# A change to a kernel

A Trainium2 kernel in Tile for eight cores. Each change is traced through the code before it is run; then its result is given, and at the end why.

## The inputs

From the reference program:

~~~python
kernel_name = 'mk_decoder_postln_d1_seqx_r4_25ef60'
~~~

The reference program's inputs, by name, type and shape, before any split over the cores:

~~~text
x: bfloat16 [32, 256, 256]
ctx_1024: bfloat16 [32, 256, 256]
L0_attn_W_in: bfloat16 [1024, 256]
L0_attn_b_in: bfloat16 [1024]
L0_attn_conv_w: bfloat16 [512, 1, 3]
L0_attn_conv_b: bfloat16 [512]
L0_attn_W_x: bfloat16 [96, 512]
L0_attn_W_dt: bfloat16 [512, 64]
L0_attn_b_dt: bfloat16 [512]
L0_attn_A_log: bfloat16 [512, 16]
L0_attn_W_out: bfloat16 [256, 512]
L0_attn_b_out: bfloat16 [256]
L0_xattn_w_q: bfloat16 [256, 256]
L0_xattn_b_q: bfloat16 [256]
L0_xattn_w_k: bfloat16 [256, 256]
L0_xattn_b_k: bfloat16 [256]
L0_xattn_w_v: bfloat16 [256, 256]
L0_xattn_b_v: bfloat16 [256]
L0_xattn_w_o: bfloat16 [256, 256]
L0_xattn_b_o: bfloat16 [256]
L0_ffn_w1: bfloat16 [8, 256, 704]
L0_ffn_w3: bfloat16 [8, 256, 704]
L0_ffn_w2: bfloat16 [8, 704, 256]
~~~

## The kernel

This version passes the check below. Parts that the changes do not touch are left out, as marked.

~~~python
import numpy as np
import ml_dtypes
import concourse.bass as bass
from concourse import mybir
from concourse.replica_groups import PhysicalAddress, get_dma_mask_from_physical, logical_to_physical_core_id
F32 = mybir.dt.float32
BF = mybir.dt.bfloat16
F16 = mybir.dt.float16
AF = mybir.ActivationFunctionType
OP = mybir.AluOpType
AX = mybir.AxisListType
PSUM = bass.MemoryType.PSUM
NBLK = 8
NMAC = 4
# ... lines 15 to 18 left out
def _constants():
    ident = np.eye(128, dtype=np.float32)
# ... lines 21 to 30 left out
    for k in range(2):
        i2[:, k, k * 128:(k + 1) * 128] = 2.0 * ident
# ... lines 33 to 35 left out
    allc = np.concatenate([ident, ones0, cm.reshape(128, -1), i2.reshape(128, -1), blk, hm], axis=1)
    return allc.astype(ml_dtypes.bfloat16)
def kernel(tc, ins, outs):
    nc = tc.nc
    V, S, G, T, SP = nc.vector, nc.scalar, nc.gpsimd, nc.tensor, nc.sync
    out = outs[0]
# ... lines 42 to 48 stand in the diff
        def pool(name, bufs=1, **kw):
            return es.enter_context(tc.tile_pool(name=name, bufs=bufs, **kw))
        P1 = pool("persist")
        big = pool("big", 2, space=PSUM)
        yps = pool("yps", 1, space=PSUM)
        mmp = pool("mmp", 3, space=PSUM)
        def mm():
            return mmp.tile([128, 512], F32, name="mm")
        FE = pool("fe", 8)
        FE2 = pool("fe2", 2)
        AB = pool("ab", 2)
        BCp = pool("bc", 3)
        cst = P1.tile([128, NCC], BF, name="cst")
        ident = cst[:, 0:128]
        E0 = cst[:, 128:640]
        cmask = cst[:, 640:896].rearrange("p (a b) -> p a b", a=2)
        I2 = cst[:, 896:1408].rearrange("p (a b) -> p a b", a=2)
        blkm = cst[:, 1408:1536]
        headm = cst[:, 1536:1540]
# ... lines 68 to 73 stand in the diff
        wbT = P1.tile([128, 8, 128], BF, name="wbT")
        wxT = P1.tile([128, 4, 96], BF, name="wxT")
        wdT = P1.tile([128, 4, 128], BF, name="wdT")
        woutT = P1.tile([128, 4, 256], BF, name="woutT")
        boutr = P1.tile([128, 256], BF, name="boutr")
        wqT = P1.tile([128, 3, 512], BF, name="wqT")
        woT = P1.tile([128, 2, 256], BF, name="woT")
        bor = P1.tile([128, 256], BF, name="bor")
        diagA = P1.tile([128, 4, NST, 128], BF, name="diagA")
        kT = P1.tile([128, 4, 1024], BF, name="kT")
        va = P1.tile([128, 8, 16, 17], BF, name="va")
        xp = P1.tile([128, NBLK, 128], BF, name="xp")
        mhalf = P1.tile([128, 2], F32, name="mhalf")
        eps = 1e-5
        mneg = P1.tile([128, 4, 128], BF, name="mneg")
        def ld(pool_, shape, name, eng, src, dst=None):
            t = pool_.tile(shape, BF, name=name)
            eng.dma_start(out=t[:] if dst is None else dst(t), in_=src)
            return t
        W = pool("work", 1)
        WS = pool("works", 1)
        late = ExitStack()
        P0 = P2 = late.enter_context(tc.tile_pool(name="setup", bufs=1))
        win = P0.tile([128, 8, 256], BF, name="win")
        SP.dma_start(out=win[:, 0:4], in_=ins["L0_attn_W_in"][0:512, :].rearrange("(p a) k -> p a k", a=4))
        cw = ld(P0, [128, 4, 3], "cw", S, ins["L0_attn_conv_w"][:, :, :].rearrange("(p a) o j -> p a (o j)", a=4))
        al = ld(P0, [128, 4, NST], "al", S, ins["L0_attn_A_log"][:, :].rearrange("(p a) n -> p a n", a=4))
# ... lines 101 to 107 stand in the diff
        bi = P0.tile([128, 2, 4], BF, name="bi")
        S.dma_start(out=bi[:], in_=ins["L0_attn_b_in"][:].rearrange("(h p a) -> p h a", h=2, a=4))
        SP.dma_start(out=win[:, 4:8], in_=ins["L0_attn_W_in"][512:1024, :].rearrange("(p a) k -> p a k", a=4))
        wxn = ld(P0, [96, 512], "wxn", S, ins["L0_attn_W_x"][:, :])
        wdn = P0.tile([128, 4, 128], BF, name="wdn")
        V.memset(wdn[:], 0.0)
        SP.dma_start(out=wdn[:, :, 0:64], in_=ins["L0_attn_W_dt"][:, :].rearrange("(p a) r -> p a r", a=4))
        SP.dma_start(out=wdn[:, :, 96:97], in_=ins["L0_attn_b_dt"][:].rearrange("(p a o) -> p a o", a=4, o=1))
        load_x(1, SP)
        load_x(2, SP)
        V.memset(xp[96:128], 0.0)
        V.memset(xp[96:97], 1.0)
        V.memset(xT[:, :, 0:2, :], 0.0)
        wbn = P0.tile([128, 8, 128], BF, name="wbn")
        V.memset(wbn[:], 0.0)
        G.memset(mhalf[:], -0.5)
        m10 = P1.tile([128, 1], F32, name="m10")
        G.memset(m10[:], -10.0)
        ev_i = [0]
        def evac(out_, in_, mul=None, eng=None):
            ev_i[0] += 1
            e = eng or ("V" if ev_i[0] % 2 else "S")
            if e == "V":
                if mul is None:
                    V.tensor_copy(out=out_, in_=in_)
                else:
                    V.tensor_scalar(out=out_, in0=in_, scalar1=mul, scalar2=None, op0=OP.mult)
            else:
                S.activation(out=out_, in_=in_, func=AF.Copy, scale=1.0 if mul is None else mul)
        def mmb(n=8):
            return mmp.tile([128, 8, 128], BF, name="mm")
        def xtrans(m):
            ps = mmb()
            for bp in range(2):
# ... lines 142 to 149 stand in the diff
        ea = P0.tile([128, 4, NST], F32, name="ea")
        S.activation(out=ea[:], in_=al[:], func=AF.Exp)
        cwf = P0.tile([128, 4, 3], F32, name="cwf")
        V.tensor_copy(out=cwf[:], in_=cw[:])
        wj = P0.tile([128, 3, 4, 256], BF, name="wj")
        for j in range(3):
            for a in range(4):
                V.tensor_scalar(out=wj[:, j, a, :], in0=win[:, a, :], scalar1=cwf[:, a, j:j + 1], scalar2=None, op0=OP.mult)
# ... lines 158 to 161 left out
        for k in range(2):
            V.tensor_copy(
                out=xT[:, k, 0:2, :].rearrange("p t (b c) -> p t b c", b=4)[:, :, :, 1:4],
                in_=xT[:, k, 64:66, :].rearrange("p t (b c) -> p t b c", b=4)[:, :, :, 0:3])
        for j in range(3):
            ps = mmb()
            for k in range(2):
                for a in range(4):
                    T.transpose(out=ps[:, k * 4 + a, :], in_=wj[:, j, a, k * 128:(k + 1) * 128], identity=ident)
            evac(wcT[:, j].rearrange("p k (a c) -> p (k a) c", a=4), ps[:], eng="SVS"[j])
        V.tensor_tensor(out=wbn[:, 0:4, 0:3], in0=cw[:], in1=bi[:, 0, :].unsqueeze(2).broadcast_to([128, 4, 3]), op=OP.mult)
        V.tensor_copy(out=wbn[:, 0:4, 3:4], in_=cb[:].unsqueeze(2))
        V.tensor_copy(out=wbn[:, 4:8, 3:4], in_=bi[:, 1, :].unsqueeze(2))
        ps = mmb()
        for a in range(8):
            T.transpose(out=ps[:, a, :], in_=wbn[:, a, :], identity=ident)
        evac(wbT[:], ps[:], eng="V")
        def more_weights():
            ps = mmb()
            for a in range(4):
                T.transpose(out=ps[:, a, 0:96], in_=wxn[:].rearrange("r (p a) -> r a p", a=4)[:, a, :], identity=ident[0:96, 0:96])
            V.tensor_scalar(out=wxT[:, :, 0:64], in0=ps[:, 0:4, 0:64], scalar1=0.5, scalar2=None, op0=OP.mult)
            V.tensor_scalar(out=wxT[:, :, 64:80], in0=ps[:, 0:4, 64:80], scalar1=0.25, scalar2=None, op0=OP.mult)
            V.tensor_scalar(out=wxT[:, :, 80:96], in0=ps[:, 0:4, 80:96], scalar1=0.5, scalar2=None, op0=OP.mult)
            ps = mmb()
            for a in range(4):
                T.transpose(out=ps[:, a, :], in_=wdn[:, a, :], identity=ident)
            evac(wdT[:], ps[:, 0:4, :], eng="S")
        def res_weights():
            ps = mmb()
            for k in range(2):
                for a in range(4):
                    T.transpose(out=ps[:, k * 4 + a, :], in_=win[:, 4 + a, k * 128:(k + 1) * 128], identity=ident)
            evac(wrT[:].rearrange("p k (a c) -> p (k a) c", a=4), ps[:], eng="S")
        def setup_attn():
            V.memset(wqT[:], 0.0)
            V.memset(va[:, :, :, 16:17], 1.0)
            V.memset(mneg[:], 0.0)
            V.memset(boutr[:], 0.0)
            V.memset(bor[:], 0.0)
            SP.dma_start(out=boutr[0:1, :], in_=ins["L0_attn_b_out"][:].unsqueeze(0))
            SP.dma_start(out=bor[0:1, :], in_=ins["L0_xattn_b_o"][:].unsqueeze(0))
            ctxn = ld(P2, [128, 8, 256], "ctxn", SP, ins["ctx_1024"][:, :, :].flatten_outer_dims().rearrange("(a p) k -> p a k", p=128))
            yield 1
            def load_qk(name, bname):
                w = P2.tile([128, 2, 384], BF, name="wn_" + name)
                V.memset(w[:, :, 256:384], 0.0)
                SP.dma_start(out=w[:, :, 0:256], in_=ins[name][:, :].rearrange("(e p) k -> p e k", e=2))
                SP.dma_start(out=w[:, :, 256:257], in_=ins[bname][:].rearrange("(e p o) -> p e o", e=2, o=1))
                return w
            def tr_qk(w, dst):
# ... lines 213 to 228 left out
            bvr = P2.tile([128, 256], BF, name="bvr")
# ... lines 230 to 249 left out
            for q, w in enumerate((wvn, wonn)):
                for k in range(2):
                    for e in range(2):
                        T.transpose(out=ps[:, q * 4 + k * 2 + e, :], in_=w[:, e, k * 128:(k + 1) * 128], identity=ident)
            yield 1
            evac(wvT[:].rearrange("p k (e c) -> p (k e) c", e=2), ps[:, 0:4, :], eng="S")
            evac(woT[:].rearrange("p k (e c) -> p (k e) c", e=2), ps[:, 4:8, :], eng="S")
            ps = mmb()
            for e in range(2):
                for a in range(4):
                    T.transpose(out=ps[:, a * 2 + e, :], in_=won[:, e, :].rearrange("e (p a) -> e a p", a=4)[:, a, :], identity=ident)
            yield 1
            evac(woutT[:].rearrange("p a (e c) -> p (a e) c", e=2), ps[:], mul=0.5, eng="S")
            for g in range(4):
                for hh in range(2):
                    ps = mm()
                    for k in range(2):
                        T.matmul(ps[:], lhsT=wkT[:, k, g * 128:(g + 1) * 128], rhs=ctxT[:, k, hh * 512:(hh + 1) * 512], start=(k == 0), stop=False)
                    T.matmul(ps[:], lhsT=wkT[:, 2, g * 128:(g + 1) * 128], rhs=E0, start=False, stop=True)
                    yield 1
                    evac(kT[:, g, hh * 512:(hh + 1) * 512], ps[:], eng="S")
            for a in range(0, 8, 2):
                ps = mm()
                for i in range(2):
# ... lines 274 to 276 left out
                    T.matmul(o, lhsT=E0[:, 0:128], rhs=bvr[:], start=False, stop=True)
                yield 1
                evac(va[:, a:a + 2, :, 0:16], ps[:].rearrange("p (a h i) -> p a h i", a=2, h=16), eng="S")
            yield from shift_check()
            late.close()
            FWb.append(es.enter_context(tc.tile_pool(name="ffw", bufs=4)))
            yield 4
            yield from load_experts(0)
        safe = []
        def shift_check():
            sc = P1.tile([1, 8], F32, name="sc")
            pk = mm()
            for gp in range(2):
                ksq = P2.tile([128, 2, 1024], BF, name="ksq", tag="ctxn")
                V.tensor_tensor(out=ksq[:], in0=kT[:, 2 * gp:2 * gp + 2, :], in1=kT[:, 2 * gp:2 * gp + 2, :], op=OP.mult)
                yield 1
                for g in range(2):
                    for kb in range(8):
                        i = (gp * 2 + g) * 8 + kb
                        T.matmul(pk[:, i * 4:(i + 1) * 4], lhsT=ksq[:, g, kb * 128:(kb + 1) * 128], rhs=headm, start=True, stop=True)
            yield 1
            km = P2.tile([128, 4, 4], F32, name="km")
            V.tensor_reduce(out=km[:], in_=pk[:, 0:128].rearrange("p (g b s) -> p g s b", g=4, s=4), axis=AX.X, op=OP.max)
            kmb = P2.tile([128, 4, 4], BF, name="kmb")
            V.tensor_copy(out=kmb[:], in_=km[:])
            g0 = mm()
            for g in range(4):
                for k in range(2):
                    w = wqT[:, k, g * 128:(g + 1) * 128]
                    T.matmul(g0[:, g * 128:(g + 1) * 128], lhsT=w, rhs=w, start=(k == 0), stop=(k == 1))
            yield 1
            gs = P2.tile([128, 4, 128], BF, name="gs", tag="wvn")
            V.tensor_tensor(out=gs[:], in0=g0[:].rearrange("p (g c) -> p g c", g=4), in1=blkm.unsqueeze(1).broadcast_to([128, 4, 128]), op=OP.mult)
            for it in range(2):
                g1 = mm()
# ... lines 312 to 314 left out
                gs = P2.tile([128, 4, 128], BF, name="gs", tag=("wonn", "wvn")[it])
                S.activation(out=gs[:].rearrange("p g c -> p (g c)"), in_=g1[:], func=(AF.Copy, AF.Square)[it])
                yield 1
            rw = P2.tile([128, 4], F32, name="rw")
# ... lines 319 to 325 stand in the diff
            T.matmul(pr[0:16, 0:128], lhsT=kmb[:].rearrange("p g s -> p (g s)"), rhs=ident, start=True, stop=True)
            for g in range(4):
                T.matmul(pr[0:1, 128 + g * 4:132 + g * 4], lhsT=rwb[:, g:g + 1], rhs=headm, start=True, stop=True)
            yield 3
            k16 = P2.tile([16, 1], F32, name="k16")
            V.tensor_reduce(out=k16[:], in_=pr[0:16, 0:128], axis=AX.X, op=OP.max)
            k16b = P2.tile([16, 1], BF, name="k16b")
            V.tensor_copy(out=k16b[:], in_=k16[:])
            yield 1
            T.matmul(pr[0:1, 160:176], lhsT=k16b[:], rhs=ident[0:16, 0:16], start=True, stop=True)
            yield 1
            kk = P2.tile([1, 16], F32, name="kk")
            V.tensor_copy(out=kk[:], in_=pr[0:1, 160:176])
            V.tensor_reduce(out=sc[:, 0:1], in_=kk[:], axis=AX.X, op=OP.max)
            for _ in range(3):
# ... lines 341 to 347 stand in the diff
            V.tensor_reduce(out=sc[:, 2:3], in_=bs[:], axis=AX.X, op=OP.max)
            ex = P2.tile([1, 3], F32, name="ex")
            V.memset(ex[:, 0:1], 0.5)
            V.memset(ex[:, 1:2], 1.0 / 16)
            V.memset(ex[:, 2:3], 0.5)
            yield 1
            G.tensor_tensor(out=sc[:, 3:6], in0=sc[:, 0:3], in1=ex[:], op=OP.pow)
            yield 2
            V.tensor_tensor(out=sc[:, 6:7], in0=sc[:, 3:4], in1=sc[:, 5:6], op=OP.mult)
            V.scalar_tensor_tensor(out=sc[:, 7:8], in0=sc[:, 4:5], scalar=16.07, in1=sc[:, 6:7], op0=OP.mult, op1=OP.add)
            fl = P1.tile([1, 1], mybir.dt.int32, name="fl")
            V.tensor_scalar(out=fl[:], in0=sc[:, 7:8], scalar1=4.0 * 76.0 / 1.01, scalar2=None, op0=OP.is_le)
            yield 2
            safe.append(nc.values_load(fl[0:1, 0:1], engines=[mybir.EngineType.PE, mybir.EngineType.DVE], min_val=0, max_val=1))
        FWb = []
        u2s, sr2s, dus, dels, bBs, bCs, ats, bts = {}, {}, {}, {}, {}, {}, {}, {}
        def front(blocks, first=False):
            n = len(blocks)
            rl = {}
            eg = FE2.tile([128, n, 512], BF, name="eg", bufs=1)
            for i, j in enumerate(blocks):
                hp = mm()
                cmi = 0 if j == 0 else 1
                for a in range(4):
                    o = hp[:, a * 128:(a + 1) * 128]
                    T.matmul(o, lhsT=wbT[:, a, :], rhs=cmask[:, cmi, :], start=True, stop=False)
                    for tap in range(3):
                        for k in range(2):
                            T.matmul(o, lhsT=wcT[:, tap, k, a * 128:(a + 1) * 128],
                                     rhs=xT[:, k, 8 * j + tap:8 * j + tap + 8, :].rearrange("p t c -> p (t c)"),
# ... lines 378 to 381 left out
                th = FE2.tile([128, 512], BF, name="th")
                S.activation(out=th[:], in_=hp[:], func=AF.Tanh, scale=0.5)
                yield 1
                u2 = FE.tile([128, 4, 128], BF, name="u2", bufs=7)
                V.scalar_tensor_tensor(out=u2[:].rearrange("p a c -> p (a c)"), in0=th[:], scalar=1.0, in1=hp[:], op0=OP.add, op1=OP.mult)
# ... lines 387 to 389 left out
                pp = mm()
# ... lines 391 to 393 left out
                evac(xp[0:96, j, :], pp[0:96, 0:128], eng="S")
                yield 1
                SP.dma_start(out=bcd[j].rearrange("h r c -> r h c"), in_=xp[64:96, j, :].rearrange("r (h c) -> r h c", h=2))
                dp = mm()
# ... lines 398 to 404 stand in the diff
                S.activation(out=eg[:, i, :], in_=ab[:], func=AF.Exp, scale=-1.0)
                u2s[j], rl[j] = u2, rr
                if not first:
                    yield 1
                    yield from front_res(j)
            S.activation(out=eg[:], in_=eg[:], func=AF.Ln, bias=1.0)
            yield 2 + n
            for i, j in enumerate(blocks):
                V.tensor_tensor(out=rl[j][:], in0=eg[:, i, :], in1=rl[j][:], op=OP.add)
                u2f = u2s[j][:].rearrange("p a c -> p (a c)")
                V.tensor_tensor(out=u2f, in0=rl[j][:], in1=u2f, op=OP.mult)
                dels[j], dus[j] = rl[j][:].rearrange("p (a c) -> p a c", a=4), u2s[j]
                yield 1
        def front_res(j):
            rp = mm()
            for a in range(4):
                o = rp[:, a * 128:(a + 1) * 128]
                T.matmul(o, lhsT=wbT[:, 4 + a, :], rhs=cmask[:, 1, :], start=True, stop=False)
                for k in range(2):
                    T.matmul(o, lhsT=wrT[:, k, a * 128:(a + 1) * 128],
                             rhs=xT[:, k, 2 + 8 * j:10 + 8 * j, :].rearrange("p t c -> p (t c)"),
                             start=False, stop=(k == 1))
            yield 2
            th = FE2.tile([128, 512], BF, name="th")
            S.activation(out=th[:], in_=rp[:], func=AF.Tanh, scale=0.5)
            yield 1
            sr2 = FE.tile([128, 4, 128], BF, name="sr2")
            V.scalar_tensor_tensor(out=sr2[:].rearrange("p a c -> p (a c)"), in0=th[:], scalar=1.0, in1=rp[:], op0=OP.add, op1=OP.mult)
            sr2s[j] = sr2
        y2Ts = {}
        def load_bc(jj):
# ... lines 436 to 438 left out
            for q, t in enumerate((bBs[jj], bCs[jj])):
                SP.dma_start(out=t[:].rearrange("p a b -> p (a b)"),
                             in_=bcd[j, hf, q * 16:q * 16 + 16].rearrange("a b -> (a b)").partition_broadcast(128))
        def prep_b(jj, a, eng=None):
            j, hf = jj // 2, jj % 2
            if a == 0:
                bts[jj] = AB.tile([128, 4, NST, 64], BF, name="bt", bufs=3)
            du = dus[j][:, a, hf * 64:(hf + 1) * 64]
            (eng or G).tensor_tensor(out=bts[jj][:, a], in0=du.unsqueeze(1).broadcast_to([128, NST, 64]), in1=bBs[jj][:], op=OP.mult)
        def prep_a(jj, a):
            j, hf = jj // 2, jj % 2
            if a == 0:
                ats[jj] = AB.tile([128, 4, NST, 64], F16, name="at")
            ps = big.tile([128, 2, 512], F32, name="big")
            for n in range(NST):
                T.matmul(ps[:, n // 8, (n % 8) * 64:(n % 8 + 1) * 64], lhsT=diagA[:, a, n, :], rhs=dels[j][:, a, hf * 64:(hf + 1) * 64], start=True, stop=True)
            S.activation(out=ats[jj][:, a].rearrange("p n c -> p (n c)"), in_=ps[:].rearrange("p a b -> p (a b)"), func=AF.Exp, scale=-1.0)
        def step(jj, t):
# ... lines 457 to 461 left out
            for ap in range(2):
                sl = slice(2 * ap, 2 * ap + 2)
                tmp = W.tile([128, 2, NST, 16], BF, name="tmp", bufs=2)
                V.tensor_tensor(out=tmp[:], in0=at[:, sl, :, t * 16:(t + 1) * 16], in1=hp[:, sl], op=OP.mult)
                tmps.append(tmp)
            yield
            for ap in range(2):
                sl = slice(2 * ap, 2 * ap + 2)
                V.tensor_tensor(out=bt[:, sl, :, t * 16:(t + 1) * 16], in0=tmps[ap][:], in1=bt[:, sl, :, t * 16:(t + 1) * 16], op=OP.add)
            yield
        yps_t = {}
        def cmul(jj, ap):
            V.tensor_tensor(out=ats[jj][:].bitcast(BF)[:, 2 * ap:2 * ap + 2], in0=bts[jj][:, 2 * ap:2 * ap + 2],
                            in1=bCs[jj][:].unsqueeze(1).broadcast_to([128, 2, NST, 64]), op=OP.mult)
        def nsum(jj, ap):
            if ap == 0:
                yps_t[jj] = yps.tile([128, 4, 64], F32, name="yp")
            hc, yp = ats[jj][:].bitcast(BF), yps_t[jj]
            for n in range(NST):
                T.matmul(yp[:, 2 * ap:2 * ap + 2, :], lhsT=ident, rhs=hc[:, 2 * ap:2 * ap + 2, n, :], start=(n == 0), stop=(n == NST - 1))
        def youts(jj):
# ... lines 483 to 542 stand in the diff
            FW = FWb[0]
            for c in range(4):
                e = 2 * c + par
                w1 = FW.tile([128, 2, 768], BF, name="w1")
                w3 = FW.tile([128, 2, 768], BF, name="w3")
                w2 = FW.tile([128, 6, 256], BF, name="w2")
                V.memset(w1[:, :, 704:768], 0.0)
                V.memset(w3[:, :, 704:768], 0.0)
                V.memset(w2[64:128, 5, :], 0.0)
                SP.dma_start(out=w1[:, :, 0:704], in_=ins["L0_ffn_w1"][e].rearrange("(k p) f -> p k f", k=2))
                SP.dma_start(out=w3[:, :, 0:704], in_=ins["L0_ffn_w3"][e].rearrange("(k p) f -> p k f", k=2))
                SP.dma_start(out=w2[:, 0:5, :], in_=ins["L0_ffn_w2"][e][0:640, :].rearrange("(f p) d -> p f d", p=128))
# ... lines 555 to 689 stand in the diff
            def advance(self):
                self.cnt -= self.rate
                while self.cnt <= 0 and self.gens:
                    try:
                        self.cnt += next(self.gens[0])
                    except StopIteration:
                        self.gens.pop(0)
                if not self.gens:
                    self.cnt = 0.0
# ... lines 699 to 705 stand in the diff
            res_weights()
            yield 1
            yield from front_res(0)
            xtrans(1)
            yield 1
            yield from front_res(1)
# ... lines 712 to 716 left out
        posts = Stream(1.25)
        streams = [fronts, attn, posts]
        def slot():
            for st in streams:
                st.advance()
        def post_all(m):
            yield from post(m)
            if m > 0:
                receive(m - 1)
            if m == 1:
                yield from load_experts(1)
        def need(j):
            while j not in dels:
                fronts.advance()
        NJ = 2 * NBLK
        for q in range(2):
            load_bc(q)
        for a in range(4):
            prep_a(0, a)
            prep_b(0, a, V if a < 3 else G)
        for jj in range(NJ):
            nx = jj + 1 if jj + 1 < NJ else None
            st = [step(jj, t) for t in range(4)]
            def go(t):
                next(st[t], None)
# ... lines 742 to 757 left out
                load_bc(jj + 2)
            slot()
            go(1)
            if jj > 0:
# ... lines 762 to 767 stand in the diff
            slot()
            go(2)
            slot()
            go(2)
# ... lines 772 to 781 left out
            cmul(jj, 0)
            slot()
            cmul(jj, 1)
            nsum(jj, 0)
# ... lines 786 to 791 stand in the diff
~~~

## The check

Each version is built for the chip and then run in the instruction-level simulator with its race detector on. The run must end, and the outputs must be finite and agree with the reference within bounds. A version can fail by a data race, a semaphore race, a deadlock, NaN or inf, wrong values, a read of memory that it has not written, or a refusal by the build. The simulator fills memory that was never written with NaN and refuses most reads of bytes that still belong to an earlier tile. Tile gives a tile its slot at its first write; tiles of one tag take their slots in the order in which the code first writes them, while other ready work may be reordered; a deadlock over slots is found when the kernel is built. The race detector takes semaphore waits and drains, with what follows from them, as order. Queue order serves between TensorE's matmuls and transposes, except in the row-tile case below; on another engine it does not order a compute instruction's write after an earlier compute instruction's read, whatever the distance. It also counts as data races, when nothing orders them, two engines on one PSUM bank and 32-partition quadrant, reads included; two matmuls from different row tiles of one tiling mode into one bank and quadrant; and two Pool instructions in which different Q7 cores both read or both write the same 16 partitions, the cores being counted from each operand's start partition. A wait on an engine's compute instruction covers its earlier compute instructions. Most reads of SBUF or PSUM bytes last written under another tensor's name are refused, padding included.

## Change 1, to the kernel above

~~~diff
--- before.py
+++ after.py
@@ -42,7 +42,8 @@
     const_np = _constants()
     NCC = const_np.shape[1]
     ctab = nc.inline_tensor(const_np, name="ctab")
-    gb = nc.dram_tensor("gb", [NMAC, 2, 2, 8, 64, 256], BF)
+    gb = nc.dram_tensor("gb", [NMAC - 1, 2, 2, 8, 64, 256], BF)
+    gbh = nc.dram_tensor("gbh", [2, 4, 8, 32, 256], BF)
     bcd = nc.dram_tensor("bcd", [NBLK, 2, 32, 64], BF)
     from contextlib import ExitStack
     with ExitStack() as es:
@@ -68,6 +69,7 @@
         xr = P1.tile([128, NMAC, 2, 256], BF, name="xr")
         xflat = ins["x"][:, :, :].flatten_outer_dims()
         xv = xflat.rearrange("(bp c m t) k -> m bp c t k", bp=2, c=8, m=NMAC)
+        xvh = xflat.rearrange("(c m h t) k -> m h c t k", c=16, m=NMAC, h=2)
         xT = P1.tile([128, 2, 66, 16], BF, name="xT")
         wcT = P1.tile([128, 3, 2, 512], BF, name="wcT")
         wrT = P1.tile([128, 2, 512], BF, name="wrT")
@@ -101,7 +103,7 @@
         SP.dma_start(out=cst[:], in_=ctab[:])
         def load_x(m, eng):
             for bp in range(2):
-                eng.dma_start(out=xr[:, m, bp, :], in_=xv[m, bp])
+                eng.dma_start(out=xr[:, m, bp, :], in_=(xvh if m == 3 else xv)[m, bp])
         load_x(0, SP)
         load_x(3, S)
         cb = ld(P0, [128, 4], "cb", S, ins["L0_attn_conv_b"][:].rearrange("(p a) -> p a", a=4))
@@ -142,8 +144,11 @@
                 for k in range(2):
                     T.transpose(out=ps[:, k * 2 + bp, :], in_=xr[:, m, bp, k * 128:(k + 1) * 128], identity=ident)
             for k in range(2):
-                evac(xT[:, k, 2 + 16 * m:18 + 16 * m, :].rearrange("p t (i c) -> p t i c", i=2),
-                     ps[:, 2 * k:2 * k + 2, :].rearrange("p i (c t) -> p t i c", c=8), eng="SV"[k])
+                dst, src = xT[:, k, 2 + 16 * m:18 + 16 * m, :], ps[:, 2 * k:2 * k + 2, :]
+                if m == 3:
+                    evac(dst.rearrange("p (h t) c -> p h t c", h=2), src.rearrange("p h (c t) -> p h t c", c=16), eng="SV"[k])
+                else:
+                    evac(dst.rearrange("p t (i c) -> p t i c", i=2), src.rearrange("p i (c t) -> p t i c", c=8), eng="SV"[k])
         def diag(a):
             G.tensor_tensor(out=diagA[:, a], in0=ident.unsqueeze(1).broadcast_to([128, NST, 128]),
                             in1=ea[:, a].unsqueeze(2).broadcast_to([128, NST, 128]), op=OP.mult)
@@ -319,7 +324,7 @@
             V.tensor_reduce(out=rw[:], in_=gs[:], axis=AX.X, op=OP.add)
             rwb = P2.tile([128, 4], BF, name="rwb")
             V.tensor_copy(out=rwb[:], in_=rw[:])
-            bq = P2.tile([1, 256], BF, name="bq")
+            bq = P2.tile([1, 256], BF, name="bq", tag="bvr")
             SP.dma_start(out=bq[:], in_=ins["L0_xattn_b_q"][:].unsqueeze(0))
             yield 1
             pr = mm()
@@ -341,7 +346,7 @@
                 V.tensor_tensor(out=kk[:], in0=kk[:], in1=kk[:], op=OP.mult)
             V.tensor_tensor(out=kk[:], in0=kk[:], in1=pr[0:1, 128:144], op=OP.mult)
             V.tensor_reduce(out=sc[:, 1:2], in_=kk[:], axis=AX.X, op=OP.max)
-            bsq = P2.tile([1, 256], F32, name="bsq")
+            bsq = P2.tile([1, 256], F32, name="bsq", tag="wxn")
             V.tensor_tensor(out=bsq[:], in0=bq[:], in1=bq[:], op=OP.mult)
             bs = P2.tile([1, 16], F32, name="bs")
             V.tensor_reduce(out=bs[:], in_=bsq[:].rearrange("p (h i) -> p h i", i=16), axis=AX.X, op=OP.add)
@@ -398,7 +403,7 @@
                 for a in range(4):
                     T.matmul(dp[:, a * 128:(a + 1) * 128], lhsT=wdT[:, a, :], rhs=xp[:, j, :], start=True, stop=True)
                 yield 1
-                ab = FE2.tile([128, 512], F32, name="abst", bufs=1)
+                ab = FE2.tile([128, 512], F16, name="abst", bufs=1)
                 S.activation(out=ab[:], in_=dp[:], func=AF.Abs)
                 rr = FE.tile([128, 512], BF, name="rr", bufs=7)
                 V.tensor_scalar(out=rr[:], in0=dp[:], scalar1=0.0, scalar2=None, op0=OP.max)
@@ -483,60 +488,71 @@
             j, hf, m, q = jj // 2, jj % 2, jj // 4, jj % 4
             if q == 0:
                 y2Ts[m] = W.tile([128, 4, 256], BF, name="y2T", bufs=2)
-            dst = y2Ts[m][:].rearrange("p a (c t) -> p a t c", t=16)[:, :, q * 4:q * 4 + 4, :]
+            if m == 3:
+                dst = y2Ts[m][:].rearrange("p a (h c t) -> p a h t c", h=2, t=8)[:, :, q // 2, (q % 2) * 4:(q % 2) * 4 + 4, :]
+            else:
+                dst = y2Ts[m][:].rearrange("p a (c t) -> p a t c", t=16)[:, :, q * 4:q * 4 + 4, :]
             sr = sr2s[j][:].rearrange("p a (t c) -> p a t c", c=16)[:, :, hf * 4:hf * 4 + 4, :]
             V.tensor_tensor(out=dst, in0=yps_t[jj][:].rearrange("p a (t c) -> p a t c", c=16), in1=sr, op=OP.mult)
-        def layernorm(ps, dst, epsv):
-            st = W.tile([128, 2, 6], F32, name="st")
-            mv = W.tile([128, 2, 2], F32, name="mv")
-            rs = W.tile([128, 2], F32, name="rs")
-            nm = W.tile([128, 2], F32, name="nm")
-            for i in range(2):
-                V.bn_stats(out=st[:, i, :], in_=ps[:, i, :])
-            for i in range(2):
-                V.bn_aggr(out=mv[:, i, :], in_=st[:, i, :])
-            G.tensor_scalar(out=rs[:], in0=mv[:, :, 1], scalar1=epsv, scalar2=None, op0=OP.add)
-            G.tensor_tensor(out=rs[:], in0=rs[:], in1=mhalf[:], op=OP.pow)
-            yield 3
-            V.scalar_tensor_tensor(out=nm[:], in0=mv[:, :, 0], scalar=-1.0, in1=rs[:], op0=OP.mult, op1=OP.mult)
-            for i in range(2):
-                S.activation(out=dst[:, i, :], in_=ps[:, i, :], func=AF.Identity, scale=rs[:, i:i + 1], bias=nm[:, i:i + 1])
-            yield 1
-        def transpose_tok(src, dst, perm=False):
+        I32 = mybir.dt.int32
+        def layernorm(ps, dst, epsv, tiles):
+            n = len(tiles)
+            st = W.tile([128, 2, 6], F32, name="st", bufs=2)
+            mv = W.tile([128, 2, 2], F32, name="mv", bufs=2)
+            r = W.tile([128, 4, 2], F32, name="rs", bufs=2)
+            for q, i in enumerate(tiles):
+                V.bn_stats(out=st[:, q, :], in_=ps[:, i, :])
+            for q, i in enumerate(tiles):
+                V.bn_aggr(out=mv[:, q, :], in_=st[:, q, :])
+            v, y, t, nm = (r[:, q, 0:n] for q in range(4))
+            V.tensor_scalar(out=v, in0=mv[:, 0:n, 1], scalar1=epsv, scalar2=None, op0=OP.add)
+            V.tensor_scalar(out=y.bitcast(I32), in0=v.bitcast(I32), scalar1=1, scalar2=None, op0=OP.logical_shift_right)
+            V.tensor_scalar(out=y.bitcast(I32), in0=y.bitcast(I32), scalar1=-1.0, scalar2=float(0x5f3759df), op0=OP.mult, op1=OP.add)
+            for _ in range(2):
+                V.scalar_tensor_tensor(out=t, in0=v, scalar=-0.5, in1=y, op0=OP.mult, op1=OP.mult)
+                V.tensor_tensor(out=t, in0=t, in1=y, op=OP.mult)
+                V.scalar_tensor_tensor(out=y, in0=t, scalar=1.5, in1=y, op0=OP.add, op1=OP.mult)
+            V.scalar_tensor_tensor(out=nm, in0=mv[:, 0:n, 0], scalar=-1.0, in1=y, op0=OP.mult, op1=OP.mult)
+            yield 2
+            for q, i in enumerate(tiles):
+                S.activation(out=dst[:, i, :], in_=ps[:, i, :], func=AF.Identity, scale=y[:, q:q + 1], bias=nm[:, q:q + 1])
+            yield 1
+        def transpose_tok(src, dst, tiles, perm=None):
             ps = mmb()
-            for i in range(2):
+            n = len(tiles)
+            for q, i in enumerate(tiles):
                 for k in range(2):
-                    T.transpose(out=ps[:, k * 2 + i, :], in_=src[:, i, k * 128:(k + 1) * 128], identity=ident)
-            yield 1
-            if perm:
+                    T.transpose(out=ps[:, k * n + q, :], in_=src[:, i, k * 128:(k + 1) * 128], identity=ident)
+            yield 1
+            cols = dst[:, :, tiles[0] * 128:(tiles[-1] + 1) * 128]
+            if perm is None:
+                evac(cols.rearrange("p k (i c) -> p (k i) c", i=n), ps[:, 0:2 * n, :], eng="S")
+            else:
                 for k in range(2):
-                    evac(dst[:, k, :].rearrange("p (c b t) -> p b c t", c=4, b=4),
-                         ps[:, 2 * k:2 * k + 2, :].rearrange("p i (b c t) -> p (i b) c t", b=2, c=4), eng="S")
-            else:
-                evac(dst[:].rearrange("p k (i c) -> p (k i) c", i=2), ps[:, 0:4, :], eng="S")
-            yield 1
-        def true_max(qT):
-            for bp in range(2):
+                    evac(cols[:, k, :].rearrange("p (c b t) -> p b c t", c=4, b=4),
+                         ps[:, n * k:n * k + n, :].rearrange("p i (b c t) -> p (i b) c t", b=4 // n, c=4), eng="S")
+            yield 1
+        def true_max(qT, tiles, nbt, TB):
+            for i in tiles:
                 mx = WS.tile([128, 4, 4], F32, name="mx")
                 for sp in range(2):
                     for gp in range(2):
                         ps = big.tile([128, 2, 512], F32, name="big")
                         for g2 in range(2):
-                            for b2 in range(2):
+                            for b2 in range(nbt):
                                 for s2 in range(2):
-                                    s, g, b = sp * 2 + s2, gp * 2 + g2, bp * 2 + b2
-                                    T.matmul(ps[64 * b2:64 * b2 + 64, s2, g2 * 256:(g2 + 1) * 256],
-                                             lhsT=qT[32 * s:32 * s + 32, g, b * 64:b * 64 + 64],
+                                    s, g = sp * 2 + s2, gp * 2 + g2
+                                    b = (i * nbt + b2) % 4
+                                    T.matmul(ps[TB * b2:TB * b2 + TB, s2, g2 * 256:(g2 + 1) * 256],
+                                             lhsT=qT[32 * s:32 * s + 32, g, i * 128 + b2 * TB:i * 128 + (b2 + 1) * TB],
                                              rhs=kT[32 * s:32 * s + 32, g, b * 256:(b + 1) * 256], start=True, stop=True)
-                        yield 1
                         V.tensor_reduce(out=mx[:, gp * 2:gp * 2 + 2, sp * 2:sp * 2 + 2].rearrange("p g s -> p s g"),
                                         in_=ps[:].rearrange("p s (g k) -> p s g k", g=2), axis=AX.X, op=OP.max)
                 V.tensor_scalar(out=mneg[:].rearrange("p g (s i) -> p g s i", i=32)[:, :, :, 16], in0=mx[:], scalar1=-1.0, scalar2=None, op0=OP.mult)
                 pt = mm()
                 for g in range(4):
                     T.matmul(pt[:, g * 128:(g + 1) * 128], lhsT=mneg[:, g, :], rhs=ident, start=True, stop=True)
-                yield 1
-                qs = qT[:, :, bp * 128:(bp + 1) * 128]
+                qs = qT[:, :, i * 128:(i + 1) * 128]
                 V.tensor_tensor(out=qs, in0=pt[:].rearrange("p (g c) -> p g c", g=4), in1=qs, op=OP.add)
         ffw = {}
         def load_experts(par):
@@ -555,135 +571,173 @@
                 SP.dma_start(out=w2[0:64, 5, :], in_=ins["L0_ffn_w2"][e][640:704, :])
                 ffw[e] = (w1, w3, w2)
                 yield 6
-        def post(m):
+        PT = {}
+        def ptile(m, name, shape):
+            if (m, name) not in PT:
+                PT[m, name] = W.tile(shape, BF, name=name)
+            return PT[m, name]
+        def post(m, half=None):
             par = m // 2
+            tiles = [0, 1] if half is None else [half]
+            nbt, TB = (2, 64) if half is None else (4, 32)
+            c0, c1 = tiles[0] * 128, (tiles[-1] + 1) * 128
+            N = c1 - c0
             y2T = y2Ts[m]
             ps = mm()
             psv = ps[:].rearrange("p (i c) -> p i c", i=2)
-            for bp in range(2):
-                T.matmul(psv[:, bp], lhsT=ident, rhs=xr[:, m, bp, :], start=True, stop=False)
-                T.matmul(psv[:, bp], lhsT=E0[:, 0:128], rhs=boutr[:], start=False, stop=False)
+            for i in tiles:
+                T.matmul(psv[:, i], lhsT=ident, rhs=xr[:, m, i, :], start=True, stop=False)
+                T.matmul(psv[:, i], lhsT=E0[:, 0:128], rhs=boutr[:], start=False, stop=False)
                 for a in range(4):
-                    T.matmul(psv[:, bp], lhsT=y2T[:, a, bp * 128:(bp + 1) * 128], rhs=woutT[:, a, :], start=False, stop=(a == 3))
-            x1 = W.tile([128, 2, 256], BF, name="x1")
+                    T.matmul(psv[:, i], lhsT=y2T[:, a, i * 128:(i + 1) * 128], rhs=woutT[:, a, :], start=False, stop=(a == 3))
+            x1 = ptile(m, "x1", [128, 2, 256])
             yield 2
-            yield from layernorm(psv, x1, eps)
-            x1T = W.tile([128, 2, 256], BF, name="x1T")
-            yield from transpose_tok(x1, x1T)
+            yield from layernorm(psv, x1, eps, tiles)
+            x1T = ptile(m, "x1T", [128, 2, 256])
+            yield from transpose_tok(x1, x1T, tiles)
             qp = big.tile([128, 2, 512], F32, name="big")
-            qpv = qp[:].rearrange("p a (g c) -> p (a g) c", g=2)
+            qpv = qp[:].rearrange("p a (g c) -> p (a g) c", g=2)[:, :, 0:N]
             for g in range(4):
                 for k in range(2):
-                    T.matmul(qpv[:, g], lhsT=wqT[:, k, g * 128:(g + 1) * 128], rhs=x1T[:, k, :], start=(k == 0), stop=False)
-                T.matmul(qpv[:, g], lhsT=wqT[:, 2, g * 128:(g + 1) * 128], rhs=E0[:, 0:256], start=False, stop=True)
+                    T.matmul(qpv[:, g], lhsT=wqT[:, k, g * 128:(g + 1) * 128], rhs=x1T[:, k, c0:c1], start=(k == 0), stop=False)
+                T.matmul(qpv[:, g], lhsT=wqT[:, 2, g * 128:(g + 1) * 128], rhs=E0[:, 0:N], start=False, stop=True)
             yield 2
-            qT = W.tile([128, 4, 256], BF, name="qT")
-            S.activation(out=qT[:].rearrange("p g c -> p (g c)"), in_=qp[:].rearrange("p a c -> p (a c)"), func=AF.Copy)
+            qT = ptile(m, "qT", [128, 4, 256])
+            S.activation(out=qT[:, :, c0:c1], in_=qpv, func=AF.Copy)
             yield 1
             with tc.If(safe[0] < 1):
-                for _ in true_max(qT):
-                    pass
-            o = W.tile([128, 2, 256], BF, name="o")
-            for bp in range(2):
+                true_max(qT, tiles, nbt, TB)
+            o = ptile(m, "o", [128, 2, 256])
+            for i in tiles:
                 Ps = []
-                for b2 in range(2):
-                    b = bp * 2 + b2
-                    Pt = WS.tile([128, 2, 2, 4, 2, 64], BF, name="Pt", bufs=2)
-                    for sp in range(2):
-                        ps = big.tile([128, 2, 512], F32, name="big")
-                        for g in range(4):
-                            for kt in range(2):
-                                for s2 in range(2):
-                                    s = sp * 2 + s2
-                                    T.matmul(ps[:, s2, (g * 2 + kt) * 64:(g * 2 + kt + 1) * 64],
-                                             lhsT=kT[32 * s:32 * s + 32, g, b * 256 + kt * 128:b * 256 + (kt + 1) * 128],
-                                             rhs=qT[32 * s:32 * s + 32, g, b * 64:b * 64 + 64], start=True, stop=True)
-                        yield 1
-                        S.activation(out=Pt[:, sp].rearrange("p s g k c -> p (s g k c)"), in_=ps[:].rearrange("p a c -> p (a c)"), func=AF.Exp, scale=0.25, bias=m10[:])
-                    Ps.append(Pt)
+                if half is None:
+                    for b2 in range(2):
+                        b = i * 2 + b2
+                        Pt = WS.tile([128, 2, 2, 4, 2, 64], BF, name="Pt", bufs=2)
+                        for sp in range(2):
+                            ps = big.tile([128, 2, 512], F32, name="big")
+                            for g in range(4):
+                                for kt in range(2):
+                                    for s2 in range(2):
+                                        s = sp * 2 + s2
+                                        T.matmul(ps[:, s2, (g * 2 + kt) * 64:(g * 2 + kt + 1) * 64],
+                                                 lhsT=kT[32 * s:32 * s + 32, g, b * 256 + kt * 128:b * 256 + (kt + 1) * 128],
+                                                 rhs=qT[32 * s:32 * s + 32, g, b * 64:b * 64 + 64], start=True, stop=True)
+                            yield 1
+                            S.activation(out=Pt[:, sp].rearrange("p s g k c -> p (s g k c)"), in_=ps[:].rearrange("p a c -> p (a c)"), func=AF.Exp, scale=0.25, bias=m10[:])
+                        Ps.append(lambda s, g, kt, Pt=Pt: Pt[:, s // 2, s % 2, g, kt, :])
+                else:
+                    for bp in range(2):
+                        Pt = WS.tile([128, 2, 2, 2, 4, 2, 32], BF, name="Pt", bufs=2)
+                        for b2 in range(2):
+                            b = bp * 2 + b2
+                            ps = big.tile([128, 2, 512], F32, name="big")
+                            for sp in range(2):
+                                for g in range(4):
+                                    for kt in range(2):
+                                        for s2 in range(2):
+                                            s = sp * 2 + s2
+                                            T.matmul(ps[:, s2, (sp * 8 + g * 2 + kt) * 32:(sp * 8 + g * 2 + kt + 1) * 32],
+                                                     lhsT=kT[32 * s:32 * s + 32, g, b * 256 + kt * 128:b * 256 + (kt + 1) * 128],
+                                                     rhs=qT[32 * s:32 * s + 32, g, c0 + b * 32:c0 + b * 32 + 32], start=True, stop=True)
+                            yield 1
+                            S.activation(out=Pt[:, b2].rearrange("p s a g k c -> p (s a g k c)"), in_=ps[:].rearrange("p a c -> p (a c)"), func=AF.Exp, scale=0.25, bias=m10[:])
+                            Ps.append(lambda s, g, kt, Pt=Pt, b2=b2: Pt[:, b2, s % 2, s // 2, g, kt, :])
                 yield 1
                 pv = mm()
                 pvv = pv[:, 0:272].rearrange("p (h i) -> p h i", i=17)
                 for h in range(16):
                     g, s = h // 4, h % 4
                     for kt in range(2):
-                        for b2 in range(2):
-                            T.matmul(pvv[64 * b2:64 * b2 + 64, h, :], lhsT=Ps[b2][:, s // 2, s % 2, g, kt, :],
-                                     rhs=va[:, (bp * 2 + b2) * 2 + kt, h, :], start=(kt == 0), stop=(kt == 1))
+                        for b2 in range(nbt):
+                            T.matmul(pvv[TB * b2:TB * b2 + TB, h, :], lhsT=Ps[b2](s, g, kt),
+                                     rhs=va[:, ((i * nbt + b2) % 4) * 2 + kt, h, :], start=(kt == 0), stop=(kt == 1))
                 yield 2
-                rec = W.tile([128, 16], F32, name="rec")
+                rec = W.tile([128, 16], F32, name="rec", bufs=2)
                 V.reciprocal(out=rec[:], in_=pvv[:, :, 16])
-                V.tensor_tensor(out=o[:, bp, :].rearrange("p (h i) -> p h i", i=16), in0=pvv[:, :, 0:16],
+                V.tensor_tensor(out=o[:, i, :].rearrange("p (h i) -> p h i", i=16), in0=pvv[:, :, 0:16],
                                 in1=rec[:].unsqueeze(2).broadcast_to([128, 16, 16]), op=OP.mult)
-            oT = W.tile([128, 2, 256], BF, name="oT")
-            yield 1
-            yield from transpose_tok(o, oT)
+            oT = ptile(m, "oT", [128, 2, 256])
+            yield 1
+            yield from transpose_tok(o, oT, tiles)
             ps = mm()
             psv = ps[:].rearrange("p (i c) -> p i c", i=2)
-            for bp in range(2):
-                T.matmul(psv[:, bp], lhsT=ident, rhs=x1[:, bp, :], start=True, stop=False)
-                T.matmul(psv[:, bp], lhsT=E0[:, 0:128], rhs=bor[:], start=False, stop=False)
+            for i in tiles:
+                T.matmul(psv[:, i], lhsT=ident, rhs=x1[:, i, :], start=True, stop=False)
+                T.matmul(psv[:, i], lhsT=E0[:, 0:128], rhs=bor[:], start=False, stop=False)
                 for k in range(2):
-                    T.matmul(psv[:, bp], lhsT=oT[:, k, bp * 128:(bp + 1) * 128], rhs=woT[:, k, :], start=False, stop=(k == 1))
-            x2 = W.tile([128, 2, 256], BF, name="x2")
+                    T.matmul(psv[:, i], lhsT=oT[:, k, i * 128:(i + 1) * 128], rhs=woT[:, k, :], start=False, stop=(k == 1))
+            x2 = ptile(m, "x2", [128, 2, 256])
             yield 2
-            yield from layernorm(psv, x2, eps)
-            x2T = W.tile([128, 2, 256], BF, name="x2T")
-            yield from transpose_tok(x2, x2T, perm=True)
-            x2Tv = x2T[:].rearrange("p k (c f) -> p k c f", c=4)
+            yield from layernorm(psv, x2, eps, tiles)
+            x2T = ptile(m, "x2T", [128, 2, 256])
+            yield from transpose_tok(x2, x2T, tiles, perm=True)
+            x2Tv = x2T[:, :, c0:c1].rearrange("p k (c f) -> p k c f", c=4)
             fo = mm()
             fov = fo[:].rearrange("p (i c) -> p i c", i=2)
-            for cp in range(2):
-                hs = []
-                for c2 in range(2):
-                    c = cp * 2 + c2
-                    w1, w3, w2 = ffw[2 * c + par]
+            fin = ptile(m, "fin", [128, 2, 256])
+            TE = N // 4
+            NE = 64 // TE
+            for i in tiles:
+                hs = {}
+                base = 0 if half is not None else 2 * i
+                for u in range(2):
+                    es_ = [base + u * NE + q for q in range(NE)]
                     gu = big.tile([128, 2, 512], F32, name="big")
-                    for wi, w in enumerate((w1, w3)):
-                        for f in range(6):
-                            for k in range(2):
-                                T.matmul(gu[:, wi, f * 64:(f + 1) * 64], lhsT=w[:, k, f * 128:(f + 1) * 128], rhs=x2Tv[:, k, c], start=(k == 0), stop=(k == 1))
+                    guv = gu[:, :, 0:384].rearrange("p w (e f c) -> p w e f c", e=NE, f=6)
+                    for wi in range(2):
+                        for q, c in enumerate(es_):
+                            for f in range(6):
+                                for k in range(2):
+                                    T.matmul(guv[:, wi, q, f, :], lhsT=ffw[2 * c + par][wi][:, k, f * 128:(f + 1) * 128], rhs=x2Tv[:, k, c], start=(k == 0), stop=(k == 1))
                     yield 1
                     th = W.tile([128, 384], BF, name="fth", bufs=2)
                     S.activation(out=th[:], in_=gu[:, 0, 0:384], func=AF.Tanh, scale=0.5)
                     yield 1
                     sg = W.tile([128, 384], BF, name="fsg")
                     V.scalar_tensor_tensor(out=sg[:], in0=th[:], scalar=1.0, in1=gu[:, 0, 0:384], op0=OP.add, op1=OP.mult)
-                    hh = W.tile([128, 6, 64], BF, name="fh", bufs=4)
-                    V.tensor_tensor(out=hh[:].rearrange("p f c -> p (f c)"), in0=sg[:], in1=gu[:, 1, 0:384], op=OP.mult)
-                    hs.append((c, hh, w2))
-                yield 1
-                for i in range(8):
-                    for c2 in range(2):
-                        c, hh, w2 = hs[c2]
-                        oo = fov[64 * c2:64 * c2 + 64, cp, :]
-                        if i < 2:
-                            T.matmul(oo, lhsT=x2Tv[:, i, c], rhs=I2[:, i, :], start=(i == 0), stop=False)
+                    hh = W.tile([128, NE, 6, TE], BF, name="fh", bufs=4)
+                    V.tensor_tensor(out=hh[:].rearrange("p e f c -> p (e f c)"), in0=sg[:], in1=gu[:, 1, 0:384], op=OP.mult)
+                    for q, c in enumerate(es_):
+                        hs[c] = hh[:, q]
+                yield 1
+                for st in range(8):
+                    for q, c in enumerate(sorted(hs)):
+                        oo = fov[TE * q:TE * q + TE, i, :]
+                        if st < 2:
+                            T.matmul(oo, lhsT=x2Tv[:, st, c], rhs=I2[:, st, :], start=(st == 0), stop=False)
                         else:
-                            T.matmul(oo, lhsT=hh[:, i - 2, :], rhs=w2[:, i - 2, :], start=False, stop=(i == 7))
-            fin = W.tile([128, 2, 256], BF, name="fin")
-            yield 2
-            yield from layernorm(fov, fin, 4 * eps)
-            send(m, 0, fin)
-            send(m, 1, fin)
-        def send(m, cp, fin):
-            src = fin[:, cp, :]
+                            T.matmul(oo, lhsT=hs[c][:, st - 2, :], rhs=ffw[2 * c + par][2][:, st - 2, :], start=False, stop=(st == 7))
+                if half is None:
+                    yield 2
+                    yield from layernorm(fov, fin, 4 * eps, [i])
+                    send(gb[m, i], m, fin[:, i, :])
+            if half is not None:
+                yield 2
+                yield from layernorm(fov, fin, 4 * eps, tiles)
+                send(gbh[half], 3 + half, fin[:, half, :])
+        def send(dst_ap, sem, src):
             for arm in tc.SwitchCoreId([mybir.EngineType.Pool], n=128):
                 rank = arm.logical % 8
                 dst = PhysicalAddress.from_phys(logical_to_physical_core_id(arm.logical - rank))
                 mask = get_dma_mask_from_physical(arm.pa.phys, dst.phys)
-                cc.remote_dma(gb[m, cp, :, rank], src, remote_sem=cc.sems[m], pid=dst.pnc, routing_id=dst.rid, dma_engine_mask=mask)
-        def receive(m):
+                cc.remote_dma(dst_ap[:, rank], src, remote_sem=cc.sems[sem], pid=dst.pnc, routing_id=dst.rid, dma_engine_mask=mask)
+        def receive(sem):
             for arm in tc.SwitchCoreId([mybir.EngineType.Pool, mybir.EngineType.SP], n=128):
                 if arm.logical % 8 == 0:
                     n = 0
                     for r in range(8):
                         sp = logical_to_physical_core_id(arm.logical + r)
-                        n += 2 * bin(get_dma_mask_from_physical(sp, arm.pa.phys)).count("1")
-                    cc.wait_inc(cc.sems[m], n, acquire=[gb[m]])
-                    ov = out[:, :, :].rearrange("rb (c mm t) k -> mm c rb (t k)", c=4, mm=NMAC)
-                    gv = gb[m].rearrange("cp c2 r (b t) k -> (cp c2) (r b) (t k)", t=16)
-                    SP.dma_start(out=ov[m], in_=gv)
+                        n += bin(get_dma_mask_from_physical(sp, arm.pa.phys)).count("1")
+                    if sem < 3:
+                        cc.wait_inc(cc.sems[sem], 2 * n, acquire=[gb[sem]])
+                        ov = out[:, :, :].rearrange("rb (c mm t) k -> mm c rb (t k)", c=4, mm=NMAC)[sem]
+                        gv = gb[sem].rearrange("cp c2 r (b t) k -> (cp c2) (r b) (t k)", t=16)
+                    else:
+                        cc.wait_inc(cc.sems[sem], n, acquire=[gbh[sem - 3]])
+                        ov = out[:, :, :].rearrange("rb (c mm h t) k -> mm h c rb (t k)", c=4, mm=NMAC, h=2)[3, sem - 3]
+                        gv = gbh[sem - 3].rearrange("c r (b t) k -> c (r b) (t k)", t=8)
+                    SP.dma_start(out=ov, in_=gv)
         class Stream:
             def __init__(self, rate, *gens):
                 self.gens, self.cnt, self.rate = list(gens), 0.0, rate
@@ -699,7 +753,7 @@
             def drain(self):
                 while self.gens:
                     self.advance()
-        cc = es.enter_context(tc.collective(replica_groups=[list(range(8))], shared_outs=[gb[:]], sems=4))
+        cc = es.enter_context(tc.collective(replica_groups=[list(range(8))], shared_outs=[gb[:], gbh[:]], sems=5))
         for _ in front([0, 1], first=True):
             pass
         def res01():
@@ -762,6 +816,8 @@
                 youts(jj - 1)
                 if jj % 4 == 0:
                     posts.gens.append(post_all(jj // 4 - 1))
+                elif jj == 14:
+                    posts.gens.append(post(3, 0))
             if nx:
                 prep_b(nx, 1)
                 prep_a(nx, 2)
@@ -786,6 +842,8 @@
             slot()
         nsum(NJ - 1, 1)
         youts(NJ - 1)
-        posts.gens.append(post_all(3))
+        posts.gens.append(post(3, 1))
+        receive(2)
         posts.drain()
         receive(3)
+        receive(4)
~~~

### Trace

1. The diff, hunk by hunk:
   - `gb` shrinks to three macros; `gbh` [2,4,8,32,256] is new.
   - `xvh` and `load_x` reorder macro 3 into two half tiles.
   - `xtrans` evacuates m == 3 with h, t, c.
   - `bq` takes tag "bvr"; `bsq` takes tag "wxn".
   - `abst` becomes F16.
   - `youts` writes a half layout for m == 3.
   - `layernorm` gets a bit-trick rsqrt on VectorE and a tile list.
   - `transpose_tok` and `true_max` take tile lists, and `true_max` loses its yields.
   - `post(m, half)` handles halves through `ptile`, changing the softmax, expert and send loops.
   - `send`/`receive` use 5 semaphores.
   - The schedule adds `post(3, 0)` at jj == 14, then `post(3, 1)`, `receive(2)` and `receive(4)`.

2. Token layout of macro 3. `(c m h t)` with c = 16, m = 4, h = 2 puts 16·8 = 128 tokens in each half. `xtrans` reads columns as `(c t)`, c = 16, into `xT[:, k, 50:66]` split `(h t)`: 2·8 = 16 rows, ending at row 66 of 66. `youts` for jj = 12..15 has q = 0..3, so q // 2 = 0,0,1,1 with t offset 0,4,0,4. After `youts(13)`, called at jj = 14, half 0 is complete, and `post(3, 0)` is appended after that call. The layout is consistent.

3. Tags and dtype. `bq` (512 B) fits the `bvr` slot of [128,256] BF (512 B). `bsq` (1024 B) fits `wxn`, [96,512] BF (1024 B). Both old tiles have their last visible use in weight preparation or the va matmuls, before the new first writes. `abst` is written and read by ScalarE and is an SBUF tile, so F16 meets no PSUM write rule. These close.

4. Is the new rsqrt sound? The shift takes int32 bits. The next line computes `y*-1.0 + float(0x5f3759df)` in fp32. The Trainium skill's VectorE page says integers are exact only below 2^24. At about 1.6e9 the rounding is around 64 units in the bit pattern, a relative error near 1e-5 in the starting guess. Two Newton rounds absorb that. `r` rows 0..3 are each written before being read, over 0:n only; `mv` and `st` are likewise read only for filled tiles. `y[:, q:q + 1]` is an fp32 [128,1] scale. No failure here.

5. Do the expert loops still index correctly? For the full case N = 256, TE = 64, NE = 1, i = 0: c = 0,1; i = 1: c = 2,3. For the half case N = 128, TE = 32, NE = 2: u = 0 gives 0,1; u = 1 gives 2,3. `guv` covers 2·6·32 = 384 columns. Outputs land at partitions 0, 32, 64, 96 of `fov[:, half]`, one quadrant per interleaved group, so `start` flags do not clear each other. In the full case, the i = 0 layernorm reads the bank that i = 1 then writes; both are one tile, whose same-bank accesses by two engines are ordered by tracked dependencies. `send(gbh[half], …)` has destination [4,32,256] against [128,256], equal counts. This closes.

6. `true_max` in half form. `ps[32*b2.., s2, …]` with lhsT at rows `32*s`, s = sp*2 + s2. Each (sp, gp) allocates a new `big` tile of two banks. Bank s2 therefore receives only row tile s. For sp = 0: bank 0 gets row tile 0, bank 1 row tile 1. For sp = 1 a new tile gets 2 and 3, after the reader of the slot's previous tile. One row tile per bank holds.

7. The same question for the half softmax scores. The full branch keeps `ps = big.tile(...)` inside `for sp in range(2)`, so each tile's bank s2 sees one row tile. The half branch reads:
   `ps = big.tile([128, 2, 512], F32, name="big")`
   `for sp in range(2):` … `T.matmul(ps[:, s2, (sp * 8 + g * 2 + kt) * 32:...], lhsT=kT[32 * s:32 * s + 32, ...], rhs=qT[32 * s:32 * s + 32, ...])`.
   The tile is allocated once per b2, outside sp. By hand, b2 = 0:
   - sp = 0, g = 0, kt = 0, s2 = 0: s = 0, rows 0–31, bank 0, columns 0–31.
   - sp = 0, g = 3, kt = 1, s2 = 1: s = 1, rows 32–63, bank 1, columns 224–255.
   - sp = 1, g = 0, kt = 0, s2 = 0: s = 2, rows 64–95, bank 0, columns 256–287.
   - sp = 1, g = 3, kt = 1, s2 = 1: s = 3, rows 96–127, bank 1, columns 480–511.
   Bank 0 thus takes row tiles 0 and 2, bank 1 takes 1 and 3, all over output partitions 0–127, hence all four quadrants.

8. Does anything order those writes? No yield, reader or wait lies between sp = 0 and sp = 1; the only consumer is the `AF.Exp` activation after both. All are TensorE instructions with the same 32-row tiling, and queue order does not serve across row tiles. Disjoint columns do not help: the Trainium skill's PSUM page states that two TensorE writes from different row tiles into one bank and quadrant collide, with software left to keep them apart. The tile dependency tracking gives two TensorE instructions queue order only. The suspicion stands. `post(3, 0)` and `post(3, 1)` both execute it, four score tiles each, on every core.

9. Receive order. `receive(2)` is called after appending `post(3, 1)` but before `posts.drain()`. It would precede `send(gb[2, …])` if `post_all(2)` were still unfinished. By the yields `post(2)` costs about 54 units, at 1.25 per slot about 43 slots. The number of `slot()` calls per jj rests partly on left-out lines, so this stays a possible hang, not a shown one. Semaphores 0..4 otherwise match: macros 0–2 send two tiles (2·n), halves send one (n).

10. Weighing. The certain fault is the half branch's score tile: row tiles 0 and 2 (and 1 and 3) share a bank and quadrants with nothing between them, on every schedule. The hang at `receive(2)` is only possible. Values would likely look right apart from this. The forecast is a PSUM bank conflict reported as a data race.

Verdict before the run: it fails with a data race (chance of passing: 6 in 100).

### Result

The version failed with a data race.

~~~text
concourse.bass_interp.WorkerRaceCondition: Worker process crashed during simulation: 2 (exit code 1), 3 (exit code 1), 4 (exit code 1), 5 (exit code 1), 6 (exit code 1), 7 (exit code 1), 8 (exit code 1)
Worker 2 raised bass_rust.PsumBankConflict: PSUM bank conflict (core 1): PE WRITE(big_6507) and the earlier PE WRITE(big_6507) both use PSUM bank 0, partitions 0-31, and nothing orders them: the earlier instruction is PE instruction #6898 and engine PE is only synchronized with PE instructions through #6868. PSUM collision: two Tensor Engine matmuls from different row tiles (stationary operands at SBUF partitions 0 and 64, tiling mode 32x128) write the same PSUM bank quadrant (partitions 0-127 and 0-127) without ordering. The PE array runs different row tiles of one tiling mode concurrently; o [cut]
Prior Instruction I-6522 :  PE Matmult out=[dt.float32@big_6507_set+224:[[1024, 128], [1, 32]]] in=[dt.bfloat16@qT_6422_set+768:[[1024, 32], [1, 32]], dt.bfloat16@kT_132_set+3200:[[4096, 32], [1, 128]]] start_tensor_calc=True stop_tensor_calc=True tile_size=(32, 128) tile_position=(0, 0) ldweights=False  layer=timed_kernel
Current Instruction I-6524 :  PE Matmult out=[dt.float32@big_6507_set+256:[[1024, 128], [1, 32]]] in=[dt.bfloat16@qT_6422_set+65536:[[1024, 32], [1, 32]], dt.bfloat16@kT_132_set+262144:[[4096, 32], [1, 128]]] start_tensor_calc=True stop_tensor_calc=True tile_size=(32, 128) tile_position=(64, 0) ldweights=False  layer=timed_kernel
Prior Instruction Traceback:
File "kernel.py", line 847, in kernel
posts.drain()
File "kernel.py", line 755, in drain
self.advance()
File "kernel.py", line 748, in advance
self.cnt += next(self.gens[0])
File "kernel.py", line 640, in post
T.matmul
~~~

## Trying a fix

Steps 7 and 8 found this: I-6522 writes `big_6507` from column 224 with row tile 0, I-6524 from column 256 with row tile 64, both in bank 0. One repair is one row tile per bank, with `sp` selecting the score tile. Step 9's `receive(2)`, possibly ahead of its sends, moves too.

~~~diff
--- before.py
+++ after.py
@@ -630,18 +630,19 @@
                     for bp in range(2):
                         Pt = WS.tile([128, 2, 2, 2, 4, 2, 32], BF, name="Pt", bufs=2)
-                        for b2 in range(2):
-                            b = bp * 2 + b2
+                        for sp in range(2):
                             ps = big.tile([128, 2, 512], F32, name="big")
-                            for sp in range(2):
+                            for b2 in range(2):
+                                b = bp * 2 + b2
                                 for g in range(4):
                                     for kt in range(2):
                                         for s2 in range(2):
                                             s = sp * 2 + s2
-                                            T.matmul(ps[:, s2, (sp * 8 + g * 2 + kt) * 32:(sp * 8 + g * 2 + kt + 1) * 32],
+                                            T.matmul(ps[:, s2, (b2 * 8 + g * 2 + kt) * 32:(b2 * 8 + g * 2 + kt + 1) * 32],
                                                      lhsT=kT[32 * s:32 * s + 32, g, b * 256 + kt * 128:b * 256 + (kt + 1) * 128],
                                                      rhs=qT[32 * s:32 * s + 32, g, c0 + b * 32:c0 + b * 32 + 32], start=True, stop=True)
                             yield 1
-                            S.activation(out=Pt[:, b2].rearrange("p s a g k c -> p (s a g k c)"), in_=ps[:].rearrange("p a c -> p (a c)"), func=AF.Exp, scale=0.25, bias=m10[:])
-                            Ps.append(lambda s, g, kt, Pt=Pt, b2=b2: Pt[:, b2, s % 2, s // 2, g, kt, :])
+                            S.activation(out=Pt[:, sp].rearrange("p s b g k c -> p (s b g k c)"), in_=ps[:].rearrange("p a c -> p (a c)"), func=AF.Exp, scale=0.25, bias=m10[:])
+                        for b2 in range(2):
+                            Ps.append(lambda s, g, kt, Pt=Pt, b2=b2: Pt[:, s // 2, s % 2, b2, g, kt, :])
                 yield 1
                 pv = mm()
@@ -844,6 +845,6 @@
         youts(NJ - 1)
         posts.gens.append(post(3, 1))
+        posts.drain()
         receive(2)
-        posts.drain()
         receive(3)
         receive(4)
~~~

Bank `s2` of each score tile now takes only row tile `sp * 2 + s2`; two batches, four groups and two key tiles of 32 columns fill its 512 columns. `Pt` keeps its size, and the lambda follows the new order. Counts of tiles and yields stay. With `receive(2)` after the drain, every macro 2 send precedes it in the code. The remaining risk is a later fault in the half expert loops or in the sends, which the race hid. Chance of passing: 80 in 100.

The patched version passed the check.

The run confirms that with one row tile per bank the race is gone; the patched version was not run on a chip. The loop swap cures the fault and keeps the half-tile softmax. Moving `receive(2)` behind `posts.drain()` was not tested alone, rests on step 9's guess at left-out lines, and gives up the change's earlier place for the copy of macro 2 to `out`. The printed code shows no other place to mend.

## Why change 1 failed

The deciding rule is on the Trainium skill's PSUM page and in the message: different row tiles may not write one bank and quadrant at the same time, and TensorE queue order does not serve across them. Before the change, `ps` was allocated inside `for sp`, so no bank of a score tile took a second row tile. A chip is exposed too: the PSUM page measured error 1004 at four or more columns per matmul, and these write 32.

The trace in hindsight. The forecast was right, and step 7 decided it, with step 8 supplying the missing order. Step 7 worked columns 224–255 for bank 1; the message has the same columns in bank 0, where its first clash lies.

Step 9 left open whether `receive(2)` comes ahead of an unfinished `post_all(2)`, and its slot estimate rests on left-out lines, as it says. `cc.wait_inc` by default executes nothing and holds no engine; this core's later reads and writes of the acquired buffer, here `gb[2]`, wait for the count. The sends to `gbh` that follow are therefore not held by it. The old placement is clearly safe if `post_all(2)`, with its sends into `gb[2]`, has finished by then. The patched version puts `receive(2)` after the drain, where those sends come first in the code whatever the slot count. No run shows the old placement failing or passing.

Step 3 relies on the last visible use of `bvr` and `wxn`, with some lines left out; the passing run, which keeps both tags, bears it out.

To carry over. When a branch packs several row tiles' matmuls into one PSUM tile, list the stationary operand's start partition for each bank: two different row tiles of one tiling mode in one bank and quadrant need a wait or an explicit drain between them, even at disjoint columns; separate banks need none.
